# A change to a kernel

A Trainium2 kernel in raw Bass. Each change is traced through the code before it is run; then its result is given, and at the end why.

## The inputs

From the reference program:

~~~python
kernel_name = 'mk_conv_preact_d2_conv_nchw1024_r4_b82f04'
~~~

The reference program's inputs, by name, type and shape:

~~~text
x: float32 [16, 256, 16, 16]
L0_conv_cheb: float32 [3, 256, 256]
L0_conv_Theta: float32 [3, 16, 16]
L0_conv_W1: float32 [16]
L0_conv_W2: float32 [16, 16]
L0_conv_W3: float32 [16]
L0_conv_b_s: float32 [1, 256, 256]
L0_conv_V_s: float32 [256, 256]
L0_conv_U1: float32 [256]
L0_conv_U2: float32 [16, 256]
L0_conv_U3: float32 [16]
L0_conv_b_e: float32 [1, 16, 16]
L0_conv_V_e: float32 [16, 16]
L0_conv_tw: float32 [16, 16, 1, 3]
L0_conv_tb: float32 [16]
L0_conv_rw: float32 [16, 16]
L0_conv_rb: float32 [16]
L0_conv_gamma: float32 [16]
L0_conv_beta: float32 [16]
L1_conv_gate_w: float32 [8, 256]
L1_conv_w1: float32 [8, 256, 256]
L1_conv_w2: float32 [8, 256, 256]
L1_conv_w3: float32 [8, 256, 256]
~~~

## The kernel

This version passes the check below. Parts that the changes do not touch are left out, as marked.

~~~python
from contextlib import ExitStack
import concourse.bass as bass
from concourse import mybir
F32 = mybir.dt.float32
I32 = mybir.dt.int32
BF16 = mybir.dt.bfloat16
ALU = mybir.AluOpType
ACT = mybir.ActivationFunctionType
AX = mybir.AxisListType.X
P = 128
B, N, F, T = 16, 256, 16, 16
C = N // P
FT = F * T
TH = P // F
# ... lines 15 to 22 stand in the diff
CAP = TOKENS + P
ROW = N + 2
TILES = 2 * TOKENS // P + E
EPS = 1e-5
BITS = E.bit_length() - 1
AHEAD = 6
START = 2
ID, TRI, ONE, GRP = 0, P, 2 * P, 3 * P
BLK = 4 * P
DSC = BLK + TH + 4
EBASE = DSC + E
TIDX = EBASE + E
PCOL = TIDX + TILES
REP = PCOL + 1
NCONST = REP + FT
SIZES = dict(theta=K * 16, rw=16, tw=3 * 16, w2=T, w3=1, tb=16, rb=16, gamma=T, beta=T,
             u3=F, uu=C * 48, gate=C * E, vet=T, bet=T, w1=1)
COL, NSMALL = {}, 0
# ... lines 41 to 47 left out
class Steps:
    def __init__(self, eng, sem, turn, per_turn):
        self.eng, self.sem, self.base, self.per, self.n = eng, sem, turn * per_turn, per_turn, 0
    def __call__(self, ins):
        ins.then_inc(self.sem, 1)
        self.n += 1
        self.eng.wait_ge(self.sem, self.base + self.n)
    def then(self, ins):
        ins.then_inc(self.sem, 1)
        self.n += 1
        yield
        self.eng.wait_ge(self.sem, self.base + self.n)
    def close(self):
        assert self.n == self.per, (self.n, self.per)
def weave(*chains, along=()):
    chains = list(chains)
    while chains:
        for chain in tuple(chains):
            if next(chain, chains) is chains:
                chains.remove(chain)
        for chain in along:
            next(chain, None)
# ... lines 70 to 77 left out
def build(nc, x, consts, small, cheb, vst, bst, w13t, w2t, xrows, yrows, out):
    with ExitStack() as ctx:
        def sb(name, shape, dt=F32):
            return ctx.enter_context(nc.sbuf_tensor(name, [P] + shape, dt))
        def sem(name):
            return ctx.enter_context(nc.semaphore(name))
        bank = [ctx.enter_context(nc.psum_tensor(f"bank{i}", [P, 512], F32)) for i in range(8)]
        cst = sb("cst", [NCONST])
        sml = sb("sml", [NSMALL])
        xs = sb("xs", [B, C, FT])
# ... lines 88 to 95 left out
        thetabd = sb("thetabd", [K, TH, 16])
        rwbd = sb("rwbd", [TH, 16])
        convm = sb("convm", [H, BAND])
        convt = sb("convt", [2, BAND])
        negb = sb("negb", [16])
        tri = sb("tri", [P], BF16)
        one = sb("one", [P], BF16)
# ... lines 103 to 108 left out
        A = work[:, zs:zs + As].rearrange("p (b c k n) -> p b c k n", b=2, c=C, k=K)
        y = work[:, zs + As:].rearrange("p (b c n) -> p b c n", b=2, c=C)
        xn = work[:, 0:xs1].rearrange("p (b c n) -> p b c n", b=GB, c=C)
        uq = work[:, xs1:xs1 + GB * FT].rearrange("p (j f) -> p j f", f=F)
        st6 = sb("st6", [GB * C, 6])
        mv = sb("mv", [GB * C, 2])
        gd = sb("gd", [4, GB * C])
        gr = sb("gr", [2, GB * C])
        ca = sb("ca", [2, GB, T])
# ... lines 118 to 121 left out
        gh = sb("gh", [B, H, 48])
# ... lines 123 to 159 left out
        def over_xT(*shape):
            size = 1
            for d in shape:
# ... lines 163 to 165 left out
            names = " ".join("abcd"[:len(shape)])
            return a.rearrange(f"p ({names}) -> p {names}", **dict(zip(names.split(), shape)))
# ... lines 168 to 173 left out
        dn = over_xT(2, 4, 1)
        used[0] = 0
        yy = over_xT(4, 2, TT, N)
        ym = over_xT(4, TT, N)
# ... lines 178 to 190 stand in the diff
                 "b_y b_cen b_sq b_var b_dn b_x1 b_st b_g1 b_q b_g2 b_nb b_xn b_tk b_tkc b_gt b_gtc b_lg "
                 "b_sh b_ex b_M b_pf b_slot b_sc b_gb b_xb").split()
        s = {n: sem(n) for n in names}
        v_ln = sem("v_ln"); v_gn = sem("v_gn"); v_rt = sem("v_rt"); v_rt2 = sem("v_rt2"); v_rt3 = sem("v_rt3"); v_lq = sem("v_lq"); v_gq = sem("v_gq")
        p_x1 = sem("p_x1"); v_mx = sem("v_mx")
        sc_done = [sem("sc_done0"), sem("sc_done1")]
        v_tb = sem("v_tb"); tables = sem("tables"); fill_rows = sem("fill_rows"); fill_ready = sem("fill_ready"); fill_done = sem("fill_done")
        d_ym = sem("d_ym"); c_ld = [sem("c_ld0"), sem("c_ld1")]; c_in = sem("c_in"); c_tr = sem("c_tr"); c_xc = sem("c_xc"); c_up = sem("c_up")
        c_gl = sem("c_gl"); c_h = sem("c_h"); c_ht = sem("c_ht"); c_hc = sem("c_hc"); c_dn = sem("c_dn"); c_y = sem("c_y"); c_dd = sem("c_dd")
        c_de = sem("c_de"); c_di = sem("c_di")
        c_st = [sem(f"c_st{i}") for i in range(4)]; c_out = sem("c_out")
        d_ld = [sem(f"d_ld{i}") for i in range(4)]; d_in = sem("d_in"); d_s = sem("d_s"); d_tr = sem("d_tr")
        d_o = sem("d_o"); d_st = [sem("d_st0"), sem("d_st1")]
        cs = lambda a, n: cst[:, a:a + n]
        sm = lambda name: sml[:, COL[name]:COL[name] + SIZES[name]]
        ident = cs(ID, P)
        blk = cs(BLK + 2, TH)
        x_v = x.rearrange("b (c p) f t -> p b c (f t)", p=P)
        out_v = out.rearrange("b (c p) f t -> p b c (f t)", p=P)
        y_v = yrows[0:2 * TOKENS, :].rearrange("(w b k p) n -> p w b k n", w=2, b=B, k=TT)
        def fill_behind(eng, experts):
            for e in experts:
                r = eng.value_load(filli[0:1, e:e + 1], min_val=e * CAP, max_val=e * CAP + TOKENS)
                eng.dma_start(xrows[bass.ds(r, P), :], fill[:]).then_inc(fill_done, 16)
        block = ctx.enter_context(nc.Block())
        @block.sync
# ... lines 217 to 230 stand in the diff
            for dst, src in ((w13, w13t), (w2, w2t)):
                sp.dma_start(dst[:], src).then_inc(ld_m, 16)
            sp.wait_ge(fill_ready, 1)
            sp.dma_start(xrows[E * CAP:E * CAP + P, :], fill[:]).then_inc(fill_done, 16)
            sp.wait_ge(fill_rows, 1)
            fill_behind(sp, range(E // 2))
            sp.wait_ge(tables, 1)
            sp.wait_ge(fill_done, 16 * (E + 1))
            for q in range(2):
                sp.wait_ge(sc_done[q], 16 * 2 * TT * (B // 2))
            def load_tile(t, q):
                r = sp.value_load(itab[0:1, 1, bass.ds(t, 1)], min_val=0, max_val=E * CAP)
                sp.dma_start(xt[:, q], xrows[bass.ds(r, P), :]).then_inc(c_ld[q], 16)
            load_tile(0, 0)
            load_tile(1, 1)
            with sp.Fori(0, TILES // 2 - 1) as i:
                for q in range(2):
                    sp.wait_ge(c_ld[q], 16 * (i + 1))
                    sp.sem_inc(c_in, 1)
                    sp.wait_ge(c_tr, 2 * i + (q + 1))
                    sp.wait_ge(c_de, 2 * i + (q + 1))
                    load_tile(2 * i + (q + 2), q)
            for q in range(2):
                sp.wait_ge(c_ld[q], 16 * (TILES // 2))
                sp.sem_inc(c_in, 1)
            for q in range(4):
                sp.wait_ge(c_st[q], 16 * (TILES // 4))
            def load_d(b, q):
                sp.dma_start(yy[:, q, 0], y_v[:, 0, b]).then_inc(d_ld[q], 16)
                sp.dma_start(yy[:, q, 1], y_v[:, 1, b]).then_inc(d_ld[q], 16)
            def landed(q, pairs):
                sp.wait_ge(d_ld[q], 32 * pairs)
                sp.sem_inc(d_in, 1)
# ... lines 264 to 267 left out
            with sp.Fori(0, B // 4 - 1) as i:
                for q in range(4):
                    landed((q + 2) % 4, i + (1 if q < 2 else 2))
                    sp.wait_ge(d_s, 4 * i + (q + 1 + START))
                    load_d(4 * i + (q + 4), q)
            landed(2, B // 4)
            landed(3, B // 4)
        @block.tensor
        def _(pe):
            mm = nc.tensor.matmul
            for n in "b_gh b_pr b_L b_tr b_z b_main b_conv b_g1 b_g2 b_tk b_gt b_lg b_pf".split():
# ... lines 279 to 285 stand in the diff
            def norm_var(g):
                pe.wait_ge(a_q, g + 1)
                mm(bank[0][:, 0:GB * C], cs(GRP, P), gd[:, 2], start=True, stop=True).then_inc(a_var, 1)
            def turn_x(g, j):
                pe.wait_ge(a_xnv, GB * g + (j + 1))
                pe.wait_ge(a_xna, GB * g + (j + 1))
                pe.wait_ge(a_xT, GB * g + (j + 1))
                for h in range(H):
                    for c in range(C):
                        last = nc.tensor.transpose(bank[1 + j % 2][:, (h * C + c) * P:(h * C + c + 1) * P],
# ... lines 296 to 308 stand in the diff
                last.then_inc(a_pr, 1)
            def temporal_logits(g):
                pe.wait_ge(a_th, g + 1)
                pe.nop(nofuse=True)
                mm(bank[5][0:T, 0:GB * T], sml[0:T, COL["vet"]:COL["vet"] + T],
                   eb[0:T, 1].rearrange("p b t -> p (b t)"), start=True, stop=True).then_inc(a_er, 1)
            def turn_attention(g):
                pe.wait_ge(a_et, g + 1)
                pe.nop(nofuse=True)
                for j in range(GB):
                    last = mm(bank[6][0:T, j * (T + 1):(j + 1) * (T + 1)], eb[0:T, 0, j], i16w1[0:T, :],
                              start=True, stop=True)
                last.then_inc(a_ej, 1)
            def spread(g):
                pe.wait_ge(a_ec, g + 1)
                for h in range(H):
                    last = mm(bank[7][:, h * GB * (T + 1):(h + 1) * GB * (T + 1)],
                              cst[0:T, REP + h * P:REP + (h + 1) * P], ej[0:T].rearrange("p b t -> p (b t)"),
                              start=True, stop=True)
# ... lines 328 to 355 stand in the diff
                    pe.wait_ge(s["b_tkc"], done(b - 5))
                pe.wait_ge(s["b_gb"], done(b))
                for h in range(H):
                    last = mm(bank[0][0:48, 0:N], ghb[:, p, h], xT[:, b, h], start=(h == 0), stop=(h == H - 1))
                last.then_inc(s["b_gh"], 1)
            def product(b, p):
                pe.wait_ge(s["b_lr"], done(b))
                pe.wait_ge(s["b_exp"], done(b - 1))
                for c in range(C):
                    last = mm(bank[1][:, c * N:(c + 1) * N], lr[0:T, p, N + c * P:N + (c + 1) * P],
                              lr[0:T, p, 0:N], start=True, stop=True)
                last.then_inc(s["b_pr"], 1)
            def logits(b, p):
                pe.wait_ge(s["b_th"], done(b))
                for c in range(C):
                    for j in range(C):
                        last = mm(bank[1][:, c * N:(c + 1) * N], vs[:, j, c * P:(c + 1) * P], sg[:, p, j],
                                  start=(j == 0), stop=(j == C - 1))
                last.then_inc(s["b_L"], 1)
            def turn_softmax(b, p):
                pe.wait_ge(s["b_pn"], done(b))
                pe.wait_ge(s["b_A"], done(b - 1))
                if not isinstance(b, int) or b >= 4:
                    pe.wait_ge(s["b_sh"], done(b - 4))
                for m in range(C):
                    for n in range(C):
                        last = nc.tensor.transpose(bank[3][:, m * N + n * P:m * N + (n + 1) * P],
                                                   pn[:, n, m * P:(m + 1) * P], ident)
                last.then_inc(s["b_tr"], 1)
            def features(b, p, c):
                pe.wait_ge(s["b_xb"], done(b))
                for h in range(H):
                    pe.wait_ge(s["b_zc"], (b * 4 + (c * H + h)) + (START - 1))
                    mm(bank[4 + h][:, 0:K * P], xTb[:, p, h, c * P:(c + 1) * P],
                       thetabd[:].rearrange("p k t o -> p (k t o)"), start=True, stop=True).then_inc(s["b_z"], 1)
            def graph(b, p, h, c):
# ... lines 392 to 395 left out
                for k in range(K):
                    last = mm(bank[6][:, h * N:(h + 1) * N], z[:, p, c, k, h], A[:, p, c, k],
                              start=(c == 0 and k == 0), stop=(c == C - 1 and k == K - 1))
                if h == H - 1 and c == C - 1:
                    last.then_inc(s["b_main"], 1)
            def conv(b, p):
                pe.wait_ge(s["b_relu"], done(b))
                pe.wait_ge(s["b_y"], done(b - 1))
                for c in range(C):
# ... lines 405 to 409 left out
                    for h in range(H):
                        a = h * (FT - BAND)
                        last = mm(o[:, a:a + BAND], sgT[:, h, c * P:(c + 1) * P], convm[:, h],
# ... lines 413 to 418 left out
            def gn_var(b, p):
                pe.wait_ge(s["b_q"], done(b))
                mm(bank[2][:, 0:C], cs(GRP, P), gd2[:, 2], start=True, stop=True).then_inc(s["b_g2"], 1)
            def tokens(b, p):
                pe.wait_ge(s["b_xn"], done(b))
                pe.wait_ge(s["b_lr"], done(min(b + 4, B - 1) if isinstance(b, int) else b + 4))
                pe.wait_ge(s["b_A"], done(min(b + 3, B - 1) if isinstance(b, int) else b + 3))
                for c in range(C):
                    last = mm(bank[3][0:E, 0:FT], sm("gate")[:, c * E:(c + 1) * E], xn2[:, c], start=(c == 0),
                              stop=(c == C - 1))
                last.then_inc(s["b_gt"], 1)
                for k in range(TT):
                    for c in range(C):
                        last = nc.tensor.transpose(bank[0][:, k * N + c * P:k * N + (c + 1) * P],
                                                   xn2[:, c, k * P:(k + 1) * P], ident)
                last.then_inc(s["b_tk"], 1)
            def turn_logits(b, p):
                pe.wait_ge(s["b_gtc"], done(b))
                pe.nop(nofuse=True)
                for k in range(TT):
                    last = nc.tensor.transpose(bank[3][:, FT + k * E:FT + (k + 1) * E], lgT[0:E, k * P:(k + 1) * P],
                                               cst[0:E, ID:ID + E])
                last.then_inc(s["b_lg"], 1)
            def prefix(b, p):
                pe.wait_ge(s["b_nb"], done(min(b + 1, B - 1) if isinstance(b, int) else b + 1))
# ... lines 444 to 448 left out
                mm(bank[2][:, 80:80 + E], one[:], mb[:, 1], start=False, stop=True).then_inc(s["b_pf"], 1)
            def turn(i, q, ahead2, ahead1, now, back1, back2, back3):
# ... lines 451 to 475 left out
                if back3:
                    prefix(i - 3, 1 - q)
                if back2:
# ... lines 479 to 484 stand in the diff
            pe.wait_ge(ld_m, 32)
            pe.wait_ge(tables, 1)
            def transpose_rows(t, q):
                pe.wait_ge(c_in, t + 1)
                pe.wait_ge(c_xc, t + START - 1)
                for c in range(C):
                    last = nc.tensor.transpose(bank[q][:, c * P:(c + 1) * P], xt[:, q, c * P:(c + 1) * P], ident)
                last.then_inc(c_tr, 1)
            def experts(t, n):
                v = pe.value_load(itab[0:1, 0, bass.ds(t, 1)], min_val=0, max_val=E ** AHEAD - 1)
                return [(v >> (BITS * k)) & (E - 1) for k in range(n)]
            def up(t, q, e):
                pe.wait_ge(c_xc, t + (1 + START))
                pe.wait_ge(c_h, t + START - 1)
                for c in range(C):
                    last = mm(bank[2 + q][:, :], xc[:, q, c], w13[:, e, c].rearrange("p w n -> p (w n)"),
                              start=(c == 0), stop=(c == C - 1))
                last.then_inc(c_up, 1)
            def turn_hidden(t, q):
                pe.wait_ge(c_h, t + (1 + START))
                pe.wait_ge(c_hc, t + START - 1)
                for f in range(C):
                    last = nc.tensor.transpose(bank[6 + q][:, f * P:(f + 1) * P], hh[:, q, f], ident)
                last.then_inc(c_ht, 1)
            def down(t, q, e):
                pe.wait_ge(c_hc, t + (1 + START))
                pe.wait_ge(c_y, t + START - 1)
                for f in range(C):
                    last = mm(bank[4 + q][:, 0:N], hT[:, q, f], w2[:, e, f], start=(f == 0), stop=(f == C - 1))
                last.then_inc(c_dn, 1)
# ... lines 515 to 527 left out
            with pe.Fori(0, TILES // 4 - 1) as i:
# ... lines 529 to 537 left out
            with pe.Fori(0, B // 2) as i:
                for q in range(2):
# ... lines 540 to 542 left out
                    for c in range(C):
                        for k in range(TT):
                            last = nc.tensor.transpose(bank[6 + q][:, c * FT + k * P:c * FT + (k + 1) * P],
                                                       ys[:, q, k, c * P:(c + 1) * P], ident)
                    last.then_inc(d_tr, 1)
        @block.scalar
        def _(act):
            for n in "b_lr b_th b_exp b_relu b_sq b_xn b_ex b_zc b_xb b_tkc b_gtc b_pn".split():
# ... lines 551 to 565 stand in the diff
            def temporal_tanh(g):
                act.wait_ge(a_pb, g + 1)
                nc.scalar.activation(eb[0:T, 1], eb[0:T, 0], ACT.Tanh, scale=0.5).then_inc(a_th, 1)
# ... lines 569 to 587 stand in the diff
                nc.scalar.copy(lr[0:T, p, 0:N], bank[0][0:T, 0:N])
                nc.scalar.copy(lr[0:T, p, N:2 * N], bank[0][32:32 + T, 0:N]).then_inc(s["b_lr"], 1)
            def fetch_xT(b, p):
                act.wait_ge(s["b_conv"], done(b - 2))
                nc.scalar.copy(xTb[:, p], xT[:, b]).then_inc(s["b_xb"], 1)
            def copy_tokens(b, p):
# ... lines 594 to 597 left out
                nc.scalar.copy(xtok[:, p, :, 0:N], bank[0][:, :].rearrange("p (k n) -> p k n", k=TT)
                               ).then_inc(s["b_tkc"], 1)
            def tanh(b, p):
                act.wait_ge(s["b_bs"], done(b))
                nc.scalar.activation(sg[:, p], sg[:, p], ACT.Tanh, scale=0.5).then_inc(s["b_th"], 1)
            def exps(b, p):
                act.wait_ge(s["b_max"], done(b))
                for c in range(C):
                    ins = nc.scalar.activation(pe_[:, c], bank[1][:, c * N:(c + 1) * N], ACT.Exp,
                                               bias=nmx[:, p, 1, c:c + 1], scale=0.5,
                                               accum_out=es2[:, p, 0, c:c + 1])
                ins.then_inc(s["b_exp"], 1)
            def scale(b, p):
                act.wait_ge(s["b_rec"], done(b))
                act.wait_ge(s["b_tr"], done(b - 1))
                for c in range(C):
                    ins = nc.scalar.mul(pn[:, c], pe_[:, c], es2[:, p, 1, c:c + 1])
                ins.then_inc(s["b_pn"], 1)
            def copy_features(b, p, c):
                for h in range(H):
                    act.wait_ge(s["b_z"], (b * 4 + (c * H + h + 1)) + START)
# ... lines 619 to 629 left out
            def normalise(b, p):
                act.wait_ge(s["b_nb"], done(b))
                act.wait_ge(s["b_tk"], done(b - 1))
                for c in range(C):
                    ins = nc.scalar.activation(xn2[:, c], xs[:, b, c], ACT.Identity, bias=gr2[:, 1, c:c + 1],
                                               scale=gr2[:, 0, c:c + 1])
                ins.then_inc(s["b_xn"], 1)
# ... lines 637 to 697 left out
            def weigh_first(b):
# ... lines 699 to 701 left out
                for k in range(TT):
                    ins = nc.scalar.mul(ym[:, b % 4, k], yy[:, b % 4, 0, k], wts[:, b, 0, k:k + 1])
                ins.then_inc(d_ym, 1)
# ... lines 705 to 713 left out
            store(B - 2, 0)
            store(B - 1, 1)
            for q in range(2):
                act.wait_ge(d_st[q], 16 * (B // 2))
        @block.gpsimd
        def _(pool):
            for n in "b_x1 b_sc".split():
                pool.sem_inc(s[n], START)
            pool.sem_inc(c_out, 4)
            nc.gpsimd.memset(gh[:], 0.0).then_inc(wkp, 1)
            nc.gpsimd.memset(cnt[:], 0.0).then_inc(wkp, 1)
            nc.gpsimd.memset(fill[:], 0.0).then_inc(wkp, 1)
            pool.wait_ge(ld_c, 32)
            pool.wait_ge(wkp, 3)
            nc.gpsimd.tensor_scalar(fill[:, N:N + 1], cs(PCOL, 1), float(TOKENS), None, ALU.add).then_inc(wkp, 1)
            nc.gpsimd.tensor_scalar(fill[:, N + 1:N + 2], cs(PCOL, 1), 0.0, -1.0, ALU.mult, ALU.add).then_inc(wkp, 1)
            for k in range(TT):
                ins = nc.gpsimd.tensor_scalar(tok[:, k:k + 1], cs(PCOL, 1), float(k * P), None, ALU.add)
                ins.then_inc(wkp, 1)
# ... lines 733 to 738 stand in the diff
                over = lambda a: a.rearrange("p (u t) -> p u t", u=1).to_broadcast([P, C * 16, T])
                flat = lambda a: a.rearrange("p c (o t) -> p (c o) t", t=T)
                step(nc.gpsimd.tensor_tensor(flat(yg[:]), flat(y[:, p]), over(sm("gamma")), ALU.mult))
                step(nc.gpsimd.tensor_tensor(flat(yg[:]), flat(yg[:]), over(sm("beta")), ALU.add))
                step.close()
                nc.gpsimd.tensor_tensor(xs[:, b], xs[:, b], yg[:], ALU.add).then_inc(s["b_x1"], 1)
            def scatter(b, q):
# ... lines 746 to 748 left out
                for w in range(2):
                    for k in range(TT):
                        pool.indirect_dma_start(
                            xrows, bass.IndirectOffsetOnAxis(ap=slot[:, q, w, k:k + 1], axis=0),
                            xtok[:, q, k], None).then_inc(sc_done[q], 16)
            def landed(q, b):
                pool.wait_ge(sc_done[q], (b + (2 - q)) * (16 * TT))
                pool.sem_inc(s["b_sc"], 1)
            def turn(i, q, ahead2, ahead1, now, back1, back2, back3):
                if not isinstance(i, int) or i >= 4:
# ... lines 759 to 763 left out
            pool.wait_ge(a_gh, GROUPS)
            schedule(pool, turn)
            landed((B - 1) % 2, B - 1)
            pool.sem_inc(c_di, 4)
            def put_rows(t, q):
# ... lines 769 to 774 left out
                pool.indirect_dma_start(yrows, bass.IndirectOffsetOnAxis(ap=dest[:, q], axis=0),
# ... lines 776 to 779 left out
            with pool.Fori(0, TILES // 4 - 1) as i:
                for q in range(4):
                    put_rows(4 * i + (q + 3), (q + 3) % 4)
                    pool.wait_ge(c_st[q], 16 * (i + 1))
                    pool.sem_inc(c_out, 1)
            put_rows(TILES - 1, 3)
            for q in range(4):
                pool.wait_ge(c_st[q], 16 * (TILES // 4))
        @block.vector
        def _(dve):
# ... lines 790 to 825 stand in the diff
                yield from step.then(V.tensor_scalar(guess.bitcast(I32), bits, -1.0, MAGIC, ALU.mult, ALU.add))
                for last in (False, False, True):
                    yield from step.then(V.tensor_tensor(v[:, 2], v[:, 0], guess, ALU.mult))
                    yield from step.then(V.scalar_tensor_tensor(out=v[:, 3], in0=v[:, 2], scalar=-0.5, in1=guess, op0=ALU.mult,
                                                op1=ALU.mult))
                    if last:
# ... lines 832 to 837 left out
            def run(chain):
                for _ in chain:
                    pass
            GC = GB * C
            mask = mk[0:48].rearrange("p (u f) -> p u f", u=1).to_broadcast([48, 2 * T, F])
# ... lines 843 to 858 stand in the diff
                V.tensor_copy(gd[:, 1], bank[0][:, 0:GC])
                yield from step.then(V.tensor_tensor(gd[:, 0], mv[:, :, 0], bank[0][:, 0:GC], ALU.subtract))
                yield from step.then(V.tensor_tensor(gd[:, 0], gd[:, 0], gd[:, 0], ALU.mult))
# ... lines 862 to 867 stand in the diff
                                                            op0=ALU.mult, op1=ALU.mult))
                step.close()
# ... lines 870 to 889 stand in the diff
                bet = sml[0:T, COL["bet"]:COL["bet"] + T].rearrange("p (u t) -> p u t", u=1).to_broadcast([T, GB, T])
                e5 = bank[5][0:T, 0:GB * T].rearrange("p (b t) -> p b t", b=GB)
                V.tensor_tensor(eb[0:T, 0], e5, bet, ALU.add).then_inc(a_pb, 1)
                yield
                dve.wait_ge(a_er, g + 1)
                yield from step.then(V.tensor_reduce(es[0:T, 0], e5, AX, ALU.max))
                V.tensor_tensor(eb[0:T, 0], e5, wide(es[0:T, 0]), ALU.subtract).then_inc(a_es, 1)
                yield
                dve.wait_ge(a_ex, g + 1)
                yield from step.then(V.tensor_reduce(es[0:T, 1], eb[0:T, 2], AX, ALU.add))
                yield from step.then(V.reciprocal(es[0:T, 2], es[0:T, 1]))
                V.tensor_tensor(eb[0:T, 0], eb[0:T, 2], wide(es[0:T, 2]), ALU.mult).then_inc(a_et, 1)
                yield
                dve.wait_ge(a_ej, g + 1)
                V.tensor_copy(ej[0:T].rearrange("p b t -> p (b t)"), bank[6][0:T, 0:GB * (T + 1)]).then_inc(a_ec, 1)
                yield
# ... lines 906 to 937 stand in the diff
            def add_bs(b, p):
                dve.wait_ge(s["b_pr"], done(b))
                dve.wait_ge(s["b_L"], done(b - 2))
# ... lines 941 to 943 left out
            def row_max(b, p):
                dve.wait_ge(s["b_L"], done(b))
                step = Steps(dve, v_mx, b, 1)
                yield from step.then(V.tensor_reduce(nmx[:, p, 0], bank[1][:, :].rearrange("p (c n) -> p c n", c=C),
                                                     AX, ALU.max))
                step.close()
# ... lines 950 to 955 left out
            def weigh(b, p):
                dve.wait_ge(s["b_tr"], done(b))
                dve.wait_ge(s["b_main"], done(b - 2))
                for c in range(C):
                    p3 = bank[3][:, c * N:(c + 1) * N].rearrange("p (u n) -> p u n", u=1).to_broadcast([P, K, N])
                    ins = V.tensor_tensor(A[:, p, c], p3, chebs[:, c], ALU.mult)
                    if c == C - 1:
                        ins.then_inc(s["b_A"], 1)
# ... lines 964 to 966 left out
            def ln_a(b, p):
# ... lines 968 to 972 left out
                for c in range(C):
                    ins = V.tensor_tensor(y[:, p, c].rearrange("p (o t) -> p t o", t=T),
                                          bank[7][:, c * FT:(c + 1) * FT].rearrange("p (t o) -> p t o", o=16), nb, ALU.max)
                ins.then_inc(s["b_y"], 1)
# ... lines 977 to 982 left out
                dve.sem_inc(s["b_cen"], 1)
# ... lines 984 to 1005 left out
            def gn_stats(b, p, step):
# ... lines 1007 to 1011 left out
                for c in range(C):
                    ins = V.bn_aggr(mv2[:, c], st62[:, c])
# ... lines 1014 to 1069 left out
            def route_c(b, p):
# ... lines 1071 to 1083 left out
                dve.sem_inc(s["b_slot"], 1)
            def turn(i, q, ahead2, ahead1, now, back1, back2, back3):
# ... lines 1086 to 1122 left out
                    fetch_mix(i + 2, q)
                weave(centre())
                weave(router(route_a), statistics())
                variance = layer_norm()
# ... lines 1127 to 1132 stand in the diff
            step(V.tensor_tensor(fillf[:], cnt[:], cs(EBASE, E), ALU.add))
            step(V.tensor_copy(filli[:], fillf[:]))
            dve.sem_inc(fill_rows, 1)
            step(V.tensor_scalar(nt[:, 0], cnt[:], float(P - 1), None, ALU.add))
# ... lines 1137 to 1139 left out
            step(V.tensor_tensor_scan(nt[:, 2], cst[:, ONE:ONE + E], nt[:, 1], 0.0, ALU.mult, ALU.add))
            tl = lambda a: a.rearrange("p (u e) -> p u e", u=1).to_broadcast([P, TILES, E])
            ti = cs(TIDX, TILES)
            step(V.tensor_tensor(ge[:, 0], tl(nt[:, 2]), ti.rearrange("p (t u) -> p t u", u=1).to_broadcast([P, TILES, E]),
                                 ALU.is_le))
            step(V.tensor_reduce(tb3[:, 0], ge[:, 0], AX, ALU.add))
            step(V.tensor_tensor(ge[:, 1], ge[:, 0], tl(nt[:, 1]), ALU.mult))
            step(V.tensor_reduce(tb3[:, 1], ge[:, 1], AX, ALU.add))
# ... lines 1148 to 1162 left out
            dve.sem_inc(tables, 1)
            dve.sem_inc(c_xc, START)
            dve.sem_inc(c_h, START)
            def copy_x(t, q):
                dve.wait_ge(c_tr, t + 1)
                dve.wait_ge(c_up, t + START - 1)
                V.tensor_copy(xc[:, q].rearrange("p c k -> p (c k)"), bank[q][:, 0:C * P]).then_inc(c_xc, 1)
                dve.wait_ge(c_di, t + 1)
                V.tensor_scalar(dn[:, 0, t % 4], xt[:, q, N + 1:N + 2], tb3[:, 0, bass.ds(t, 1)], float(TOKENS),
                                ALU.not_equal, ALU.mult).then_inc(c_dd, 1)
                dve.wait_ge(c_dd, t + 1)
                V.tensor_tensor(dn[:, 1, t % 4], dn[:, 0, t % 4], xt[:, q, N:N + 1], ALU.add).then_inc(c_de, 1)
# ... lines 1175 to 1188 left out
            dve.sem_inc(d_o, START)
            dve.sem_inc(d_s, START)
            def combine(b, q):
                dve.wait_ge(d_in, b + 1)
                dve.wait_ge(d_ym, b + 1)
                for k in range(TT):
                    ins = V.scalar_tensor_tensor(out=ys[:, q, k], in0=yy[:, b % 4, 1, k], scalar=wts[:, b, 1, k:k + 1],
# ... lines 1196 to 1229 left out
def kernel(**inputs):
# ... lines 1231 to 1252 left out
    uu = np.zeros((C, P, 48), np.float32)
# ... lines 1254 to 1273 left out
~~~

## The check

Each version is built for the chip and then run in the instruction-level simulator with its race detector on. The run must end, and the outputs must be finite and agree with the reference within bounds. A version can fail by a data race, a semaphore race, a deadlock, NaN or inf, wrong values, a read of memory that it has not written, or a refusal by the build. The simulator fills memory that was never written with NaN and refuses most reads of bytes that still belong to an earlier tile.

## Change 1, to the kernel above

~~~diff
--- before.py
+++ after.py
@@ -15,8 +15,10 @@
 H = FT // P
 K = 3
 BAND = (TH + 1) * F
-GB = 4
+GB = 8
 GROUPS = B // GB
+LOADS = 4
+PAIRS = GB // 2
 E = 8
 TT = FT // P
 TOKENS = B * FT
@@ -178,13 +180,12 @@
         ys = over_xT(2, TT, N)
         oo = over_xT(2, C, FT)
         ld_c = sem("ld_c"); ld_w = sem("ld_w"); ld_m = sem("ld_m")
-        ld_x = [sem(f"ld_x{i}") for i in range(2)]
-        x_in = sem("x_in")
-        wk = sem("wk"); wkp = sem("wkp"); consts_ready = sem("consts_ready"); zeros_ready = sem("zeros_ready")
+        ld_x = [sem(f"ld_x{i}") for i in range(LOADS)]
+        wkp = sem("wkp"); consts_ready = sem("consts_ready"); zeros_ready = sem("zeros_ready")
         a_v = sem("a_v"); a_hv = sem("a_hv"); a_w = sem("a_w")
         a_stat = sem("a_stat"); a_mean = sem("a_mean"); a_q = sem("a_q"); a_var = sem("a_var"); a_nb = sem("a_nb")
         a_xnv = sem("a_xnv"); a_xna = sem("a_xna"); a_tr = sem("a_tr"); a_xT = sem("a_xT"); a_uq = sem("a_uq")
-        a_ca = sem("a_ca"); a_pr = sem("a_pr"); a_pb = sem("a_pb"); a_th = sem("a_th")
+        a_um = sem("a_um"); a_ca = sem("a_ca"); a_pr = sem("a_pr"); a_pb = sem("a_pb"); a_th = sem("a_th")
         a_er = sem("a_er"); a_es = sem("a_es"); a_ex = sem("a_ex"); a_et = sem("a_et"); a_ej = sem("a_ej")
         a_ec = sem("a_ec"); a_rep = sem("a_rep"); a_gh = sem("a_gh")
         names = ("b_gh b_lr b_pr b_bs b_th b_L b_max b_exp b_rec b_pn b_tr b_A b_z b_zc b_main b_relu b_conv "
@@ -217,14 +218,9 @@
         def _(sp):
             sp.dma_start(cst[:], consts).then_inc(ld_c, 16)
             sp.dma_start(sml[:], small).then_inc(ld_c, 16)
-            for g in range(GROUPS):
-                if g >= 2:
-                    sp.wait_ge(ld_x[g % 2], 16 * (g // 2))
-                    sp.sem_inc(x_in, 1)
-                sp.dma_start(xs[:, g * GB:(g + 1) * GB], x_v[:, g * GB:(g + 1) * GB]).then_inc(ld_x[g % 2], 16)
-            for g in range(GROUPS - 2, GROUPS):
-                sp.wait_ge(ld_x[g % 2], 16 * (g // 2 + 1))
-                sp.sem_inc(x_in, 1)
+            n = B // LOADS
+            for g in range(LOADS):
+                sp.dma_start(xs[:, g * n:(g + 1) * n], x_v[:, g * n:(g + 1) * n]).then_inc(ld_x[g], 16)
             sp.dma_start(chebs[:], cheb).then_inc(ld_w, 16)
             sp.dma_start(vs[:], vst).then_inc(ld_w, 16)
             sp.dma_start(bs[:], bst).then_inc(ld_w, 16)
@@ -279,7 +275,7 @@
                 pe.sem_inc(s[n], START)
             for c in (a_tr, c_up, c_dn, c_ht):
                 pe.sem_inc(c, START)
-            pe.wait_ge(consts_ready, 1)
+            pe.wait_ge(ld_c, 32)
             def norm_mean(g):
                 pe.wait_ge(a_stat, g + 1)
                 mm(bank[0][:, 0:GB * C], cs(GRP, P), mv[:, :, 0], start=True, stop=True).then_inc(a_mean, 1)
@@ -296,13 +292,20 @@
                                                    xn[:, j, c, h * P:(h + 1) * P], ident)
                 last.then_inc(a_tr, 1)
             def through_u(g, jj):
-                pe.wait_ge(a_ca, g + START)
+                u = PAIRS * g + jj
+                if u >= 2:
+                    pe.wait_ge(a_um, u - 1)
                 for c in range(C):
-                    last = mm(bank[3 + jj][0:48, :], sm("uu")[:, c * 48:(c + 1) * 48], xn[:, 2 * jj:2 * jj + 2, c],
+                    last = mm(bank[3 + jj % 2][0:48, :], sm("uu")[:, c * 48:(c + 1) * 48], xn[:, 2 * jj:2 * jj + 2, c],
                               start=(c == 0), stop=(c == C - 1))
                 last.then_inc(a_uq, 1)
+            def pair(g, jj):
+                turn_x(g, 2 * jj)
+                turn_x(g, 2 * jj + 1)
+                through_u(g, jj)
             def temporal_product(g):
-                pe.wait_ge(a_ca, g + (1 + START))
+                pe.wait_ge(a_ca, g + 1)
+                pe.wait_ge(a_es, g)
                 pe.nop(nofuse=True)
                 for j in range(GB):
                     last = mm(bank[5][0:T, j * T:(j + 1) * T], ca[0:T, 0, j], ca[0:T, 1, j], start=True, stop=True)
@@ -328,28 +331,22 @@
                 last.then_inc(a_rep, 1)
             norm_mean(0)
             norm_var(0)
-            for j in range(GB):
-                turn_x(0, j)
-            with pe.Fori(0, GROUPS - 1) as g:
-                through_u(g, 0)
-                norm_mean(g + 1)
-                through_u(g, 1)
-                norm_var(g + 1)
-                temporal_product(g)
-                turn_x(g + 1, 0)
-                temporal_logits(g)
-                turn_x(g + 1, 1)
-                turn_x(g + 1, 2)
-                turn_attention(g)
-                turn_x(g + 1, 3)
-                spread(g)
-            g = GROUPS - 1
-            through_u(g, 0)
-            through_u(g, 1)
-            temporal_product(g)
-            temporal_logits(g)
-            turn_attention(g)
-            spread(g)
+            for jj in range(PAIRS):
+                pair(0, jj)
+            norm_mean(1)
+            norm_var(1)
+            temporal_product(0)
+            pair(1, 0)
+            temporal_logits(0)
+            pair(1, 1)
+            turn_attention(0)
+            pair(1, 2)
+            spread(0)
+            pair(1, 3)
+            temporal_product(1)
+            temporal_logits(1)
+            turn_attention(1)
+            spread(1)
             def mix(b, p):
                 pe.wait_ge(s["b_lr"], done(b - 1))
                 if not isinstance(b, int) or b >= 5:
@@ -479,6 +476,7 @@
                     tokens(i - 2, q)
                 if back2:
                     turn_logits(i - 2, q)
+            pe.wait_ge(consts_ready, 1)
             pe.wait_ge(ld_w, 48)
             pe.wait_ge(a_gh, GROUPS)
             schedule(pe, turn)
@@ -551,15 +549,16 @@
                 act.sem_inc(s[n], START)
             act.sem_inc(a_xT, START)
             nc.scalar.preload_act_table(ACT.Exp)
-            def normalise_x(g):
-                act.wait_ge(a_nb, g + 1)
-                if not isinstance(g, int):
-                    act.wait_ge(a_uq, 2 * g)
-                for j in range(GB):
-                    nc.scalar.activation(
-                        xn[:, j, 1].rearrange("p (t f) -> p f t", f=F),
-                        xs[:, GB * g + j, 1].rearrange("p (f t) -> p f t", t=T), ACT.Identity,
-                        bias=gr[:, 1, j * C + 1:j * C + 2], scale=gr[:, 0, j * C + 1:j * C + 2]).then_inc(a_xna, 1)
+            def normalise_x(g, j):
+                if j == 0:
+                    act.wait_ge(a_nb, g + 1)
+                if g:
+                    act.wait_ge(a_tr, GB * (g - 1) + (j + 1 + START))
+                    act.wait_ge(a_uq, PAIRS * (g - 1) + (j // 2 + 1))
+                nc.scalar.activation(
+                    xn[:, j, 1].rearrange("p (t f) -> p f t", f=F),
+                    xs[:, GB * g + j, 1].rearrange("p (f t) -> p f t", t=T), ACT.Identity,
+                    bias=gr[:, 1, j * C + 1:j * C + 2], scale=gr[:, 0, j * C + 1:j * C + 2]).then_inc(a_xna, 1)
             def copy_x(g, j):
                 act.wait_ge(a_tr, GB * g + (j + 1 + START))
                 nc.scalar.copy(xT[:, GB * g + j].rearrange("p h n -> p (h n)"), bank[1 + j % 2][:, :]).then_inc(a_xT, 1)
@@ -569,19 +568,20 @@
             def temporal_exp(g):
                 act.wait_ge(a_es, g + 1)
                 nc.scalar.activation(eb[0:T, 2], eb[0:T, 0], ACT.Exp, scale=0.5).then_inc(a_ex, 1)
-            normalise_x(0)
-            for j in range(GB):
-                copy_x(0, j)
-            with act.Fori(0, GROUPS - 1) as g:
-                normalise_x(g + 1)
-                temporal_tanh(g)
-                copy_x(g + 1, 0)
-                copy_x(g + 1, 1)
-                temporal_exp(g)
-                copy_x(g + 1, 2)
-                copy_x(g + 1, 3)
-            temporal_tanh(GROUPS - 1)
-            temporal_exp(GROUPS - 1)
+            def normalise_and_copy(g, first, end):
+                for j in range(first, end):
+                    if j < GB:
+                        normalise_x(g, j)
+                    if j >= 2:
+                        copy_x(g, j - 2)
+            normalise_and_copy(0, 0, GB + 2)
+            normalise_and_copy(1, 0, 4)
+            temporal_tanh(0)
+            normalise_and_copy(1, 4, 6)
+            temporal_exp(0)
+            normalise_and_copy(1, 6, GB + 2)
+            temporal_tanh(1)
+            temporal_exp(1)
             def copy_mix(b, p):
                 act.wait_ge(s["b_gh"], done(b))
                 act.wait_ge(s["b_pr"], done(b - 2))
@@ -733,6 +733,33 @@
             pool.wait_ge(wkp, 5 + TT)
             pool.sem_inc(fill_ready, 1)
             pool.sem_inc(zeros_ready, 1)
+            G = nc.gpsimd
+            blk3 = lambda n: blk.rearrange("p (t u) -> p t u", u=1).to_broadcast([P, TH, n])
+            over_t = lambda a: a.rearrange("p (u n) -> p u n", u=1).to_broadcast([P, TH, a.shape[1]])
+            step = Steps(pool, wkp, 1, 5 + TT)
+            step.per = H * 3 + K + 5
+            for k in range(K):
+                G.tensor_tensor(thetabd[:, k], over_t(sm("theta")[:, k * 16:(k + 1) * 16]), blk3(16), ALU.mult
+                                ).then_inc(wkp, 1)
+            G.tensor_tensor(rwbd[:], over_t(sm("rw")), blk3(16), ALU.mult).then_inc(wkp, 1)
+            G.tensor_copy(tri[:], cs(TRI, P)).then_inc(wkp, 1)
+            G.tensor_copy(one[:], cs(ONE, P)).then_inc(wkp, 1)
+            step.n = K + 3
+            step(G.tensor_tensor(negb[:], sm("tb"), sm("rb"), ALU.add))
+            step(G.tensor_scalar(negb[:], negb[:], -1.0, None, ALU.mult))
+            for h in range(H):
+                def band(out_, dt):
+                    q = BLK + dt + (1 - h)
+                    on = cst[:, q:q + TH + 1].rearrange("p (t u) -> p t u", u=1).to_broadcast([P, TH + 1, 16])
+                    w = sm("tw")[:, dt * 16:(dt + 1) * 16].rearrange("p (u n) -> p u n", u=1).to_broadcast([P, TH + 1, 16])
+                    return G.tensor_tensor(out_.rearrange("p (t o) -> p t o", o=16), w, on, ALU.mult)
+                band(convm[:, h], 0)
+                band(convt[:, 0], 1)
+                step(band(convt[:, 1], 2))
+                step(G.tensor_tensor(convm[:, h], convm[:, h], convt[:, 0], ALU.add))
+                step(G.tensor_tensor(convm[:, h], convm[:, h], convt[:, 1], ALU.add))
+            step.close()
+            pool.sem_inc(consts_ready, 1)
             def ln_out(b, p):
                 pool.wait_ge(s["b_dn"], done(b))
                 step = Steps(pool, p_x1, b, 2)
@@ -790,36 +817,11 @@
             V = nc.vector
             for n in "b_gb b_bs b_max b_rec b_A b_y b_cen b_var b_dn b_st b_q b_nb b_sh b_M b_slot".split():
                 dve.sem_inc(s[n], START)
-            dve.sem_inc(a_ca, START)
             dve.wait_ge(ld_c, 32)
-            blk3 = lambda n: blk.rearrange("p (t u) -> p t u", u=1).to_broadcast([P, TH, n])
-            over_t = lambda a: a.rearrange("p (u n) -> p u n", u=1).to_broadcast([P, TH, a.shape[1]])
-            for k in range(K):
-                V.tensor_tensor(thetabd[:, k], over_t(sm("theta")[:, k * 16:(k + 1) * 16]), blk3(16), ALU.mult)
-            V.tensor_tensor(rwbd[:], over_t(sm("rw")), blk3(16), ALU.mult)
-            V.tensor_copy(tri[:], cs(TRI, P))
-            V.tensor_copy(one[:], cs(ONE, P))
             V.tensor_copy(mk[0:32], sml[0:32, COL["u3"]:COL["u3"] + F])
             V.tensor_copy(mk[32:48], cst[32:48, ID + 32:ID + 48])
             V.tensor_copy(i16w1[0:T, 0:T], cst[0:T, ID:ID + T])
             V.tensor_copy(i16w1[0:T, T:T + 1], sml[0:T, COL["w1"]:COL["w1"] + 1])
-            step = Steps(dve, wk, 0, H * 4 + 2)
-            step(V.tensor_tensor(negb[:], sm("tb"), sm("rb"), ALU.add))
-            step(V.tensor_scalar(negb[:], negb[:], -1.0, None, ALU.mult))
-            for h in range(H):
-                def band(out_, dt):
-                    q = BLK + dt + (1 - h)
-                    on = cst[:, q:q + TH + 1].rearrange("p (t u) -> p t u", u=1).to_broadcast([P, TH + 1, 16])
-                    w = sm("tw")[:, dt * 16:(dt + 1) * 16].rearrange("p (u n) -> p u n", u=1).to_broadcast([P, TH + 1, 16])
-                    return V.tensor_tensor(out_.rearrange("p (t o) -> p t o", o=16), w, on, ALU.mult)
-                band(convm[:, h], 0)
-                step(band(convt[:, 0], 1))
-                step(V.tensor_tensor(convm[:, h], convm[:, h], convt[:, 0], ALU.add))
-                step(band(convt[:, 1], 2))
-                step(V.tensor_tensor(convm[:, h], convm[:, h], convt[:, 1], ALU.add))
-            step.close()
-            dve.sem_inc(consts_ready, 1)
-            dve.wait_ge(zeros_ready, 1)
             def reciprocal_root(step, v, out_):
                 bits, guess = v[:, 1].bitcast(I32), out_
                 yield from step.then(V.tensor_scalar(bits, v[:, 0].bitcast(I32), 1, None, ALU.arith_shift_right))
@@ -843,16 +845,20 @@
             wide = lambda a: a.rearrange("p (b u) -> p b u", u=1).to_broadcast([T, GB, T])
             def stats(g):
                 step = Steps(dve, a_w, g, 1)
-                dve.wait_ge(x_in, g + 1)
-                for j in range(GC - 1):
-                    V.bn_stats(st6[:, j], xs[:, GB * g + j // C, j % C])
-                    yield
-                yield from step.then(V.bn_stats(st6[:, GC - 1], xs[:, GB * g + GB - 1, C - 1]))
+                per = GC * LOADS // GROUPS // 4
+                for j in range(GC):
+                    if j % 8 == 0:
+                        dve.wait_ge(ld_x[(GC * g + j) // 8], 16)
+                    ins = V.bn_stats(st6[:, j], xs[:, GB * g + j // C, j % C])
+                    if j < GC - 1:
+                        yield
+                yield from step.then(ins)
                 step.close()
                 dve.nop(nofuse=True)
                 for j in range(GC):
                     ins = V.bn_aggr(mv[:, j], st6[:, j])
                 ins.then_inc(a_stat, 1)
+                yield
             def norm(g):
                 step = Steps(dve, a_hv, g, 16)
                 dve.wait_ge(a_mean, g + 1)
@@ -862,6 +868,8 @@
                 V.tensor_tensor(gd[:, 2], gd[:, 0], mv[:, :, 1], ALU.add).then_inc(a_q, 1)
                 yield
                 dve.wait_ge(a_var, g + 1)
+                if g:
+                    dve.wait_ge(a_xna, GB * g)
                 yield from step.then(V.tensor_scalar(vq[:, 0, 0:GC], bank[0][:, 0:GC], EPS, None, ALU.add))
                 yield from reciprocal_root(step, vq[:, :, 0:GC], gr[:, 0])
                 yield from step.then(V.scalar_tensor_tensor(out=gr[:, 1], in0=gd[:, 1], scalar=-1.0, in1=gr[:, 0],
@@ -870,20 +878,31 @@
                 dve.sem_inc(a_nb, 1)
             def normalise_x(g):
                 for j in range(GB):
+                    if g:
+                        dve.wait_ge(a_tr, GB * (g - 1) + (j + 1 + START))
+                        dve.wait_ge(a_uq, PAIRS * (g - 1) + (j // 2 + 1))
                     V.tensor_scalar(xn[:, j, 0].rearrange("p (t f) -> p f t", f=F),
                                     xs[:, GB * g + j, 0].rearrange("p (f t) -> p f t", t=T),
                                     gr[:, 0, j * C:j * C + 1], gr[:, 1, j * C:j * C + 1], ALU.mult, ALU.add
                                     ).then_inc(a_xnv, 1)
+                    yield
             def factors(g, step):
-                for jj in range(GB // 2):
-                    dve.wait_ge(a_uq, 2 * g + (jj + 1))
-                    yield from step.then(V.tensor_tensor(uq[0:48, jj * 2 * T:(jj + 1) * 2 * T],
-                                                         bank[3 + jj][0:48, :].rearrange("p (j f) -> p j f", f=F),
-                                                         mask, ALU.mult))
                 flat = lambda a: a.rearrange("p b t -> p (b t)")
-                V.tensor_reduce(flat(ca[0:T, 0]), uq[0:T], AX, ALU.add)
-                yield
-                V.tensor_reduce(flat(ca[0:T, 1]), uq[32:32 + T], AX, ALU.add).then_inc(a_ca, 1)
+                half = GB // 2
+                for jj in range(PAIRS):
+                    dve.wait_ge(a_uq, PAIRS * g + (jj + 1))
+                    V.tensor_tensor(uq[0:48, jj * 2 * T:(jj + 1) * 2 * T],
+                                    bank[3 + jj % 2][0:48, :].rearrange("p (j f) -> p j f", f=F),
+                                    mask, ALU.mult).then_inc(a_um, 1)
+                    yield
+                    if jj % 2 == 1:
+                        w = jj // 2
+                        dve.wait_ge(a_um, PAIRS * g + (jj + 1))
+                        if g and w == 0:
+                            dve.wait_ge(a_pr, g)
+                        yield from step.then(V.tensor_reduce(flat(ca[0:48, 0, w * half:(w + 1) * half]),
+                                                             uq[0:48, w * half * T:(w + 1) * half * T], AX, ALU.add))
+                V.tensor_copy(flat(ca[0:T, 1]), flat(ca[32:32 + T, 0])).then_inc(a_ca, 1)
                 yield
             def attend(g, step):
                 dve.wait_ge(a_pr, g + 1)
@@ -906,32 +925,28 @@
                 dve.wait_ge(a_rep, g + 1)
                 for h in range(H):
                     r7 = bank[7][:, h * GB * (T + 1):(h + 1) * GB * (T + 1)].rearrange("p (b t) -> p b t", b=GB)
-                    gg = gh[:, bass.ds(GB * g, GB), h]
+                    gg = gh[:, GB * g:GB * (g + 1), h]
                     yield from step.then(V.tensor_copy(es[:, 3], r7[:, :, T]))
                     V.tensor_tensor(gg[:, :, 0:T], sm("w2").rearrange("p (u t) -> p u t", u=1).to_broadcast([P, GB, T]),
                                     es[:, 3].rearrange("p (b u) -> p b u", u=1).to_broadcast([P, GB, T]), ALU.mult)
                     yield from step.then(V.tensor_scalar(gg[:, :, 32:32 + T], r7[:, :, 0:T], sm("w3"), None, ALU.mult))
                 step.close()
                 dve.sem_inc(a_gh, 1)
-            def group(g, norm_next, stats_after):
-                step = Steps(dve, a_v, g, 9)
-                if norm_next:
-                    weave(norm(g + 1), factors(g, step))
-                    normalise_x(g + 1)
-                else:
-                    run(factors(g, step))
-                if stats_after:
-                    weave(attend(g, step), stats(g + 2))
-                else:
-                    run(attend(g, step))
+            steps = [Steps(dve, a_v, g, 9) for g in range(GROUPS)]
+            second = stats(1)
             run(stats(0))
-            run(norm(0))
-            normalise_x(0)
-            run(stats(1))
-            with dve.Fori(0, GROUPS - 2) as g:
-                group(g, True, True)
-            group(GROUPS - 2, True, False)
-            group(GROUPS - 1, False, False)
+            weave(norm(0), along=(second,))
+            run(normalise_x(0))
+            weave(factors(0, steps[0]), along=(second,))
+            run(second)
+            run(norm(1))
+            first = attend(0, steps[0])
+            weave(normalise_x(1), along=(first,))
+            later = factors(1, steps[1])
+            weave(first, along=(later,))
+            run(later)
+            dve.wait_ge(zeros_ready, 1)
+            run(attend(1, steps[1]))
             def fetch_mix(b, p):
                 dve.wait_ge(s["b_gh"], done(b - 2))
                 V.tensor_copy(ghb[:, p], gh[:, b]).then_inc(s["b_gb"], 1)
@@ -1127,6 +1142,7 @@
                 weave(attention(), along=(variance, choice))
                 weave(variance, group_norm(), matrices(), choice)
                 weave(router(route_c))
+            dve.wait_ge(consts_ready, 1)
             dve.wait_ge(ld_w, 48)
             schedule(dve, turn)
             step = Steps(dve, v_tb, 0, 21)
~~~

### Trace

1. The hunks, in order.
 - Constants: GB 4→8, so GROUPS=2, GC=16, PAIRS=4; LOADS=4.
 - Semaphores: `ld_x` becomes four, `x_in` and `wk` go, `a_um` is new.
 - sync: four loads of `xs`, one semaphore each.
 - tensor start: waits `ld_c` instead of `consts_ready`, which moves to just before `schedule`.
 - tensor: `through_u` alternates banks 3 and 4 under `a_um`; `pair` is new; `temporal_product` waits `a_ca` and `a_es`; the loop is unrolled.
 - scalar: `normalise_x(g, j)` per batch, interleaved with `copy_x`.
 - gpsimd: takes over `thetabd`, `rwbd`, `tri`, `one`, `negb`, `convm`, `convt`, counted on `wkp`.
 - vector: the constants leave; `stats`, `norm`, `normalise_x`, `factors` and the weaving are rewritten; `zeros_ready` moves; a `consts_ready` wait precedes `schedule`.

2. Shapes. Bank 7 needs 2·8·17 = 272 columns, bank 6 needs 136, bank 5 needs 128, and bank 0 needs 16. All are at most 512. The sizes of `work`, `es` and `vq` are in omitted lines, so the space total cannot be formed.

3. Loads. Each load brings 4 batches, which are 8 (batch, c) chunks. `dve.wait_ge(ld_x[(GC * g + j) // 8], 16)` gives indices 0, 1 for group 0 and 2, 3 for group 1. Each semaphore has one DMA and a wait for 16, the full count that the Trainium skill's DMA page requires. Scalar reads `xs` only after `a_nb`, which follows those waits.

4. gpsimd counts. TT=2, so `wkp` is 7 before the new block, matching the base 1·(5+TT)=7. The unwaited increments number K+1+2=6, equal to `step.n = K + 3`. Then come 2 for `negb` and 3 per h, giving 14 = `H * 3 + K + 5`. `close` holds. The operands are in SBUF, and `cst` and `sml` are covered by `pool.wait_ge(ld_c, 32)`. The bands use the same partitions throughout, hence the same cores.

5. Did removing the `wk` steps leave `mk` unordered before `mask` is read? `stats(0)` issues its last `bn_stats` after the `mk` copies and waits for it on `a_w`. ScalarE and VectorE queues are strict FIFO (PSUM page), so this closes.

6. Does `stats(1)` overwrite `mv` while `norm(0)` needs it? The weave advances `second` once a round. Rounds 1 to 16 issue `bn_stats`; round 17 issues `bn_aggr` into `mv`. `norm(0)` reads `mv` for `gd[:, 2]` in round 3, and PE's read is behind `a_mean`. It closes.

7. `factors(0)`. Masks jj=0..3 bring `a_um` to 1, 2, 3, 4. The reduces after jj=1 and jj=3 are two `a_v` steps; `attend` has 3 + 4 = 7; the sum is 9. The copy from `ca[32:32 + T, 0]` follows the waited reduces. `ca` of group 1 is guarded by `dve.wait_ge(a_pr, g)`.

8. PE, group 0. `through_u(0, 0)` and `(0, 1)` have u=0, 1 and do not wait. u=2 waits `a_um` ≥ 1, and u=3 waits ≥ 2. Vector reaches `factors(0)` after `normalise_x(0)`, which has no waits for g=0, so these are met. `norm_mean(1)` has `a_stat`=2 from step 6, and `norm(1)` on vector meets it. The guard on `gr`, `a_xna` ≥ 8, is met by scalar's group 0.

9. Is `a_v` mixed between `steps[0]` and `steps[1]`? `attend(0)` advances: 1 `a_pb`; 2 reduce; 3 `a_es`; 4 reduce; 5 reciprocal; 6 `a_et`; 7 copy and `a_ec`; 8 wait `a_rep`, then the h=0 copy; 9 `gg`; 10 and 11 h=1; 12 end. The weave with `normalise_x(1)` lasts 9 rounds (8 yields and the end), so `first` has made 9 advances. In the next weave, advances 10 and 11 issue steps 8 and 9, and advance 12 closes in round 3 before `later`'s third advance issues its reduce with base 9. The counts are 10 and 11 afterwards, so no mixing occurs.

10. Cross-engine order in group 1, rounds of `weave(normalise_x(1), along=(first,))`.
 - Round 1: `a_xnv`=9; `a_pb`=1 after `a_pr`=1.
 - Round 2: `a_xnv`=10; vector waits `a_er`. PE runs `pair(1, 0)`, with u=4 needing `a_um` ≥ 3 (it is 4), then `temporal_logits(0)` after scalar's tanh. Met.
 - Rounds 3 and 4: `a_xnv`=11, 12, `a_es`=1. `turn_x(1, 2)` and `(1, 3)` pass, u=5 needs `a_um` ≥ 4, which holds; scalar's `copy_x(1, 3)` passes and then the exp gives `a_ex`.
 - Rounds 5 and 6: `a_xnv`=13, 14; `a_et`=1.
 - Round 7: `a_xnv`=15; `a_ej` comes from `turn_attention(0)`, placed before `pair(1, 2)`. Met.
 - Round 8: `a_xnv`=16; vector then executes `dve.wait_ge(a_rep, g + 1)`, needing `spread(0)`.

11. Can PE reach `spread(0)` there? Its order is `turn_attention(0)`, `pair(1, 2)`, `spread(0)`. In `pair(1, 2)`, `turn_x(1, 4)` and `(1, 5)` need `a_xnv` ≥ 13 and 14, `a_xna` the same (scalar did j=4, 5), and `a_xT` ≥ 13 and 14 (2 + 8 + copies 0 to 3 give 14). They pass. `through_u(1, 2)` has u = 4·1 + 2 = 6, so `pe.wait_ge(a_um, u - 1)` needs 5.

12. Who gives the fifth `a_um`? Only `factors` increments it. `factors(0)` gave four. The fifth is the jj=0 mask of `factors(1)`, called `later`, whose first advance is inside `weave(first, along=(later,))`. That statement comes after the weave in which vector stands at round 8. Thus vector waits for `a_rep` from `spread(0)`, PE stands before `spread(0)` waiting for `a_um`=5, and vector must pass `a_rep` to issue it. Scalar and gpsimd never touch either semaphore. The cycle holds on every schedule.

13. Is the generator counting sound? `weave` calls `next(chain, chains)` once per chain and then advances each `along` once per round, so advance 8 of `first` falls in round 8. Even one round either way leaves `later` uncreated until that weave ends, and the weave necessarily makes 9 advances. The finding stands.

14. `gh`. gpsimd memsets it and announces `zeros_ready`; vector now waits for that only before `attend(1)`. `attend(0)` writes `gh[:, 0:8]` in advances 9 and 11 with no printed wait on gpsimd in the preprocessing before it. That is an unordered write pair, but those writes lie behind the `a_rep` wait of advance 8.

15. Weighing. The certain fault is the cycle between vector's `a_rep` wait and PE's `a_um` wait in `through_u(1, 2)`. The missing `zeros_ready` order for `attend(0)` is a second fault, but its vector writes sit behind the blocked wait. The forecast is a run that stops with the engines waiting on each other.

Verdict before the run: it deadlocks (chance of passing: 3 in 100).

### Result

The version deadlocked.

~~~text
DeadlockException: Deadlock detected!
simulate(): machine quiescent with 33 timeline(s) still parked — deadlock:
  core 0 I-1787: parked on SemWait { wait: SyncWait { sync_type: semaphore, id: 120, ant_name: Some("a_tr"), wait_mode: sem_ge_imm, wait_value: Some(17), wait_reg: None }, receive_overhead_ns: 8 }
  core 0 I-2509: parked on SemWait { wait: SyncWait { sync_type: semaphore, id: 135, ant_name: Some("a_gh"), wait_mode: sem_ge_imm, wait_value: Some(2), wait_reg: None }, receive_overhead_ns: 8 }
  core 0 I-3085: parked on SemWait { wait: SyncWait { sync_type: semaphore, id: 134, ant_name: Some("a_rep"), wait_mode: sem_ge_imm, wait_value: Some(1), wait_reg: None }, receive_overhead_ns: 7 }
[cut]
~~~

## Trying a fix

Step 12 found the cycle: the message's `a_rep` 1 is vector's wait, its `a_tr` 17 scalar's `copy_x(1, 6)`, behind PE in `through_u(1, 2)`. PE must issue `spread(0)` before `pair(1, 2)`. Step 14's missing `zeros_ready` order for `attend(0)` is mended too.

~~~diff
--- before.py
+++ after.py
@@ -341,6 +341,6 @@
             pair(1, 1)
             turn_attention(0)
+            spread(0)
             pair(1, 2)
-            spread(0)
             pair(1, 3)
             temporal_product(1)
@@ -941,4 +941,5 @@
             run(second)
             run(norm(1))
+            dve.wait_ge(zeros_ready, 1)
             first = attend(0, steps[0])
             weave(normalise_x(1), along=(first,))
@@ -946,5 +947,4 @@
             weave(first, along=(later,))
             run(later)
-            dve.wait_ge(zeros_ready, 1)
             run(attend(1, steps[1]))
             def fetch_mix(b, p):
~~~

`spread(0)` needs only `a_ec` 1, which vector gives in its seventh round after `turn_attention(0)`. Vector then passes `a_rep`, reaches `later`, and raises `a_um` to 5 and 6 for the last two pairs. The `zeros_ready` wait depends on gpsimd alone, which has no wait on vector before that increment. No count or space changes. The remaining risk is a race that the deadlock hid, in the moved constants or in left-out lines. Chance of passing: 85 in 100.

The patched version passed the check.

The run confirms that the cycle is gone; the patched version was not run on a chip. The swap cures the fault but gives up an overlap: `turn_x(1, 4)` and `turn_x(1, 5)` now queue behind `spread(0)`, though only `through_u(1, 2)` has to. By the code, splitting `pair(1, 2)` so that only `through_u(1, 2)` follows `spread(0)` would also break the cycle. The move of the `zeros_ready` wait was not tested alone, so its need is not proven by a run.

## Why change 1 failed

The deciding rule is the code's: in-order queues, and an increment that stands behind the blocked wait. Before the change, `spread(g)` preceded the next group's `through_u`, and vector waited for `zeros_ready` ahead of `stats(0)`. For `gh` the rule is that writes by two engines to the same bytes need an order carried by semaphores, directly or through other engines. On the cycle, a chip's queues would park likewise (not run).

The trace in hindsight. Steps 11 and 12 decided it, and both hold. The first result settles the cycle. Step 5 rests on queue order for the `mk` copies; the patched version leaves those copies as they were and passed. Step 14's second fault is mended in the patched version, where `dve.wait_ge(zeros_ready, 1)` stands before `attend(0, steps[0])`; no run shows that fault on its own. Step 2's space total rested on left-out lines.

To carry over. When a hand-unrolled schedule interleaves two groups on several engines, follow each new semaphore threshold to the instruction that gives that count, and check that its engine can reach it without waiting for something queued behind the waiter.
